# A change to a kernel

A Trainium2 kernel in Tile for eight cores. Each change is traced through the code before it is run; then its result is given, and at the end why.

## The reference

~~~python
import numpy as np
import jax
import jax.numpy as jnp
def _softmax(x, axis=-1):
    return jax.nn.softmax(x, axis=axis)
def _gelu(x):
    return jax.nn.gelu(x, approximate=True)
def _silu(x):
    return jax.nn.silu(x)
def _sigmoid(x):
    return jax.nn.sigmoid(x)
def _layernorm(x, axis=-1, eps=1e-05):
    m = jnp.mean(x, axis=axis, keepdims=True)
    v = jnp.var(x, axis=axis, keepdims=True)
    return (x - m) / jnp.sqrt(v + eps)
def _scatter_add(tgt, idx, src, axis=0):
    return tgt.at[idx].add(src)
def _segment_sum(src, seg, n):
    return jax.ops.segment_sum(src, seg, n)
kernel_name = 'mk_prb_d1_jaxref_r4_b4c94a'
def setup_float32(seed: int=0):
    np.random.seed(seed)
    _w = jnp.asarray
    def _L0_attn_setup():
        import jax, jax.numpy as jnp
        import numpy as np
        EMB = 256
        HEADS = 16
        HEAD_DIM = EMB // HEADS
        MAX_LEN = 250
        key = jax.random.key(0)
        ks = jax.random.split(key, 11)
        s = 0.02
        x = jax.random.normal(ks[0], (4, 256, EMB), dtype=jnp.float32)
        Wq = jax.random.normal(ks[1], (EMB, EMB), dtype=jnp.float32) * s
        bq = jnp.zeros((EMB,), dtype=jnp.float32)
        Wk = jax.random.normal(ks[2], (EMB, EMB), dtype=jnp.float32) * s
        bk = jnp.zeros((EMB,), dtype=jnp.float32)
        Wv = jax.random.normal(ks[3], (EMB, EMB), dtype=jnp.float32) * s
        bv = jnp.zeros((EMB,), dtype=jnp.float32)
        Wp = jax.random.normal(ks[4], (EMB, EMB), dtype=jnp.float32) * s
        bp = jnp.zeros((EMB,), dtype=jnp.float32)
        bias_table = jax.random.normal(ks[5], (2 * MAX_LEN - 1, HEADS), dtype=jnp.float32) * 0.02
        temperature = jnp.ones((1,), dtype=jnp.float32)
        return {'x': x, 'Wq': Wq, 'bq': bq, 'Wk': Wk, 'bk': bk, 'Wv': Wv, 'bv': bv, 'Wp': Wp, 'bp': bp, 'bias_table': bias_table, 'temperature': temperature}
    _L0_attn_in = _L0_attn_setup()
    def _L0_ffn_setup():
        import jax, jax.numpy as jnp
        import numpy as np
        def _binarize(w):
            alpha = jax.lax.stop_gradient(jnp.mean(jnp.abs(w), axis=1, keepdims=True))
            bw = alpha * jnp.sign(w)
            return w + jax.lax.stop_gradient(bw - w)
        key = jax.random.key(0)
        k1, k2, k3, k4, k5 = jax.random.split(key, 5)
        D, H = (256, 1024)
        x = jax.random.normal(k1, (64, 196, D), dtype=jnp.float32)
        w1 = jax.random.normal(k2, (H, D), dtype=jnp.float32) * 0.02
        b1 = jax.random.normal(k3, (H,), dtype=jnp.float32) * 0.02
        w2 = jax.random.normal(k4, (D, H), dtype=jnp.float32) * 0.02
        b2 = jax.random.normal(k5, (D,), dtype=jnp.float32) * 0.02
        return {'x': x, 'w1': w1, 'b1': b1, 'w2': w2, 'b2': b2}
    _L0_ffn_in = _L0_ffn_setup()
    _d = {'L0_attn_x': _L0_attn_in['x'], 'L0_attn_Wq': _L0_attn_in['Wq'], 'L0_attn_bq': _L0_attn_in['bq'], 'L0_attn_Wk': _L0_attn_in['Wk'], 'L0_attn_bk': _L0_attn_in['bk'], 'L0_attn_Wv': _L0_attn_in['Wv'], 'L0_attn_bv': _L0_attn_in['bv'], 'L0_attn_Wp': _L0_attn_in['Wp'], 'L0_attn_bp': _L0_attn_in['bp'], 'L0_attn_bias_table': _L0_attn_in['bias_table'], 'L0_attn_temperature': _L0_attn_in['temperature'], 'L0_ffn_w1': _L0_ffn_in['w1'], 'L0_ffn_b1': _L0_ffn_in['b1'], 'L0_ffn_w2': _L0_ffn_in['w2'], 'L0_ffn_b2': _L0_ffn_in['b2']}
    _x0 = _d['L0_attn_x']
    _d['L0_attn_x'] = jax.random.normal(jax.random.fold_in(jax.random.key(0), 1), (4, 2048, 256), dtype=_x0.dtype)
    del _x0
    return _d
def reference_float32(L0_attn_x, L0_attn_Wq, L0_attn_bq, L0_attn_Wk, L0_attn_bk, L0_attn_Wv, L0_attn_bv, L0_attn_Wp, L0_attn_bp, L0_attn_bias_table, L0_attn_temperature, L0_ffn_w1, L0_ffn_b1, L0_ffn_w2, L0_ffn_b2):
    def _L0_attn_ref(x, Wq, bq, Wk, bk, Wv, bv, Wp, bp, bias_table, temperature):
        import jax, jax.numpy as jnp
        import numpy as np
        EMB = 256
        HEADS = 16
        HEAD_DIM = EMB // HEADS
        MAX_LEN = 250
        B, N, C = x.shape
        H, D = (HEADS, C // HEADS)
        def split_heads(t):
            return t.reshape(B, N, H, D).transpose(0, 2, 1, 3)
        q = split_heads(x @ Wq + bq)
        k = split_heads(x @ Wk + bk)
        v = split_heads(x @ Wv + bv)
        energy = jnp.einsum('bhqd,bhkd->bhqk', q, k)
        pos = jnp.arange(N)
        rel = pos[:, None] - pos[None, :] + (N - 1)
        rel = jnp.clip(rel, 0, bias_table.shape[0] - 1)
        bias = bias_table[rel].transpose(2, 0, 1)
        energy = energy + bias[None]
        scaling = jnp.sqrt(jnp.float32(C))
        temp = jnp.clip(temperature[0], 0.1, 10.0)
        att = jax.nn.softmax(energy / (scaling * temp), axis=-1)
        out = jnp.einsum('bhqk,bhkd->bhqd', att, v)
        out = out.transpose(0, 2, 1, 3).reshape(B, N, C)
        return out @ Wp + bp
    def _L0_ffn_ref(x, w1, b1, w2, b2):
        import jax, jax.numpy as jnp
        import numpy as np
        def _binarize(w):
            alpha = jax.lax.stop_gradient(jnp.mean(jnp.abs(w), axis=1, keepdims=True))
            bw = alpha * jnp.sign(w)
            return w + jax.lax.stop_gradient(bw - w)
        bw1 = _binarize(w1)
        h = jnp.einsum('bsd,hd->bsh', x, bw1) + b1
        h = jax.nn.gelu(h, approximate=False)
        bw2 = _binarize(w2)
        out = jnp.einsum('bsh,dh->bsd', h, bw2) + b2
        return out
    x = L0_attn_x
    xn = _layernorm(x, axis=-1)
    x = x + _L0_attn_ref(xn, L0_attn_Wq, L0_attn_bq, L0_attn_Wk, L0_attn_bk, L0_attn_Wv, L0_attn_bv, L0_attn_Wp, L0_attn_bp, L0_attn_bias_table, L0_attn_temperature) + _L0_ffn_ref(xn, L0_ffn_w1, L0_ffn_b1, L0_ffn_w2, L0_ffn_b2)
    return x
_drawn_inputs = setup_float32
def setup_float32(seed=0):
    import zlib
    import numpy as np
    out = dict(_drawn_inputs(seed))
    spreads = {'L0_attn_bq': (0.0, 0.8),
     'L0_attn_bk': (0.0, 0.8),
     'L0_attn_bv': (0.0, 0.1),
     'L0_attn_bp': (0.0, 0.1)}
    factors = {'L0_attn_Wq': 8.0,
     'L0_attn_Wk': 8.0,
     'L0_attn_Wv': 8.0,
     'L0_attn_bias_table': 8.0,
     'L0_ffn_b1': 8.0,
     'L0_ffn_b2': 2.933}
    for name, (base, spread) in spreads.items():
        noise = np.random.default_rng([zlib.crc32(name.encode()), seed]).standard_normal(out[name].shape)
        drawn = base * np.exp(spread * noise) if base else spread * noise
        out[name] = jnp.asarray(drawn.astype(out[name].dtype))
    for name, factor in factors.items():
        out[name] = (out[name] * factor).astype(out[name].dtype)
    return out
def setup_inputs():
    return {k: jnp.asarray(v).astype(jnp.bfloat16) for k, v in setup_float32(0).items()}
def reference(**inputs):
    out = reference_float32(**{k: v.astype(jnp.float32) for k, v in inputs.items()})
    return jax.tree.map(lambda v: v.astype(jnp.bfloat16), out)
~~~

## The kernel

This version passes the check below. Lines that stand in the diff are not repeated here, as marked.

~~~python
# ... lines 1 to 4 stand in the diff
from contextlib import ExitStack
FP = mybir.dt.float32
BF = mybir.dt.bfloat16
ALU = mybir.AluOpType
ACTF = mybir.ActivationFunctionType
AX = mybir.AxisListType
ET = mybir.EngineType
NTOK = 2048
EMB = 256
NH = 16
NHG = 4
NT = 16
WLEN = 768
SLOTS = 3
# ... lines 19 to 25 stand in the diff
    nc = tc.nc
# ... lines 27 to 33 stand in the diff
    scr2 = nc.dram_tensor("bias_scr2", [NH, 512], BF)
# ... lines 35 to 41 stand in the diff
        ps_a = st.enter_context(tc.psum_pool(name="ps_a", bufs=1))
        ps_m = st.enter_context(tc.psum_pool(name="ps_m", bufs=1))
        st.enter_context(tc.manual_schedule(engines={ET.Activation, ET.PE, ET.DVE, ET.Pool}))
        nc.scalar.preload_act_table_set("natural_log_exp_and_others")
        xo = con.tile([128, NT, EMB], BF, name="xo")
        xv = ins["L0_attn_x"][0].rearrange("(i two p) c -> two p i c", two=2, p=128)
        own = xv[bass.ds(half, 1)].rearrange("o p i c -> (o p) i c")
        oth = xv[bass.ds(1 - half, 1)].rearrange("o p i c -> (o p) i c")
        nc.sync.dma_start(out=xo[:, 0:2], in_=own[:, 0:2])
        nc.sync.dma_start(out=xo[:, 2:4], in_=own[:, 2:4])
        wraw = {}
        def load_w(nm, eng):
            t = con.tile([128, 2, EMB], BF, name="raw" + nm)
            eng.dma_start(out=t[:], in_=ins["L0_attn_" + nm].rearrange("(k p) c -> p k c", p=128))
# ... lines 56 to 83 stand in the diff
            nc.gpsimd.memset(t[:], 0.0)
            wpad[nm] = t
        epsb = con.tile([128, 1], FP, name="epsb")
        nc.vector.memset(epsb[:], 1e-5)
        one1 = con.tile([1, 1], BF, name="one1")
# ... lines 89 to 98 stand in the diff
        bpb = con.tile([128, EMB], BF, name="bpb")
        b2b = con.tile([128, EMB], BF, name="b2b")
        b1b = con.tile([128, 8], BF, name="b1b")
        sc = con.tile([128, 1], FP, name="sc")
        bqk = con.tile([128, 3, NHG], FP, name="bqk")
# ... lines 104 to 109 stand in the diff
            for j in range(4):
                nc.sync.dma_start(out=wp_pad[32 * j:32 * j + 16, :, :], in_=wpv[j])
            nc.sync.dma_start(out=bpb[:], in_=ins["L0_attn_bp"][:].partition_broadcast(128))
            nc.sync.dma_start(out=b2b[:], in_=ins["L0_ffn_b2"][:].partition_broadcast(128))
            with nc.allow_non_contiguous_dma(reason="tiny"):
                nc.sync.dma_start(out=b1b[:], in_=ins["L0_ffn_b1"].rearrange("(t p) -> p t", p=128))
        mv = con.tile([128, NT, 2], FP, name="mv")
        rstd = con.tile([128, NT], FP, name="rstd")
        xnT = con.tile([128, 2, NTOK], BF, name="xnT")
# ... lines 119 to 160 stand in the diff
                for k in range(2):
                    nc.tensor.matmul(p[:, z, :], xnT[:, k, 128 * (i + z):128 * (i + z) + 128], wraw["Wv"][:, k, :], start=(k == 0), stop=(k == 1))
            nc.vector.tensor_copy(vt[:, i:i + 2, :, 0:16], p[:].rearrange("p z (h d) -> p z h d", d=16))
        biasT = con.tile([128, 4, NH, 128], BF, name="biasT")
        wext = con.tile([NH, WLEN], FP, name="wext")
# ... lines 166 to 172 stand in the diff
            nc.vector.tensor_copy(t498[:], pb[:, 498:499])
            nc.vector.tensor_scalar(whl[:, 0:499], pb[:, 0:499], t498[:], sc[0:NH, :], op0=ALU.subtract, op1=ALU.mult)
            nc.sync.dma_start(out=scr[:, :], in_=whl[:])
            nc.sync.dma_start(out=scr2[:, :], in_=whl[:, bass.ds(half * 256, 512)])
            sa, sb = scr[:, :], scr2[:, :]
            for blk in range(4):
                if blk < 2:
                    src = bass.AP(sa.tensor, 128 * (1 + 2 * blk), [[1, 128], [WLEN, NH], [1, 128]])
                else:
                    src = bass.AP(sb.tensor, 256 * (blk - 2), [[1, 128], [512, NH], [1, 128]])
                nc.sync.dma_start(out=biasT[:, blk], in_=src)
        alpha1 = con.tile([128, 8], FP, name="alpha1")
        b1 = con.tile([128, 8], FP, name="b1")
        w1T = con.tile([128, 2, 1024], BF, name="w1T")
        w2T = con.tile([128, 8, EMB], BF, name="w2T")
        al2 = con.tile([128, EMB], FP, name="al2")
        hT = con.tile([128, 8, 1024], BF, name="hT")
        base = con.tile([128, 8, EMB], FP, name="base")
        cb = con.tile([128, EMB], FP, name="cb")
        sg = w1p.tile([128, 8, EMB], BF, name="sg")
        sl = w1p.tile([128, 8, EMB], BF, name="sl")
# ... lines 194 to 229 stand in the diff
            for g in range(NHG):
                nc.tensor.matmul(pc[:], bvr[:, g, :], wp_pad[:, g, :], start=(g == 0), stop=(g == NHG - 1))
            nc.vector.tensor_add(cb[:], pc[:], bpb[:])
            nc.vector.tensor_add(cb[:], cb[:], b2b[:])
            for i in range(8):
                nc.gpsimd.tensor_tensor(base[:, i, :], xo[:, i, :], cb[:], op=ALU.add)
        def f_up(t):
            p = ps_s.tile([128, 2, 512], FP, name="S")
            for c in range(2):
# ... lines 239 to 251 stand in the diff
        units = []
        for bi, (q0, qw) in enumerate(QB):
            m = 512 // qw
            for g in range(NHG):
# ... lines 256 to 274 stand in the diff
            mine = ob[:, i0:i0 + n, :].rearrange("p i c -> p (i c)")
            every = dr.tile([128, 8, n * EMB], BF, name="every%d" % bi)
            with tc.collective(replica_groups=[list(range(8))], shared_outs=[every[:]], sems=1) as cc:
                (recv,) = cc.sems
                inc = cc.remote_dma_broadcast_einops(every[:], mine, remote_sem=recv, repeat="R p f -> S p R f")
# ... lines 280 to 301 stand in the diff
                for s, (bi, g, kg, j) in enumerate(tu):
                    q0, qw = QB[bi]
                    m = 512 // qw
                    if z >= m:
                        continue
                    r = slice(32 * j, 32 * j + 32)
                    kt = KORD[kg * m + z]
                    nc.tensor.matmul(S[:, s, z * qw:(z + 1) * qw], kT[r, g, 128 * kt:128 * kt + 128], qT[r, g, q0:q0 + qw], start=True, stop=True, tile_position=(32 * j, 0))
            for s, (bi, g, kg, j) in enumerate(tu):
                q0, qw = QB[bi]
                m = 512 // qw
                for z in range(m):
                    kt = KORD[kg * m + z]
                    for il in range(2):
                        if (kt, il) in BIAS and q0 <= 128 * il < q0 + qw:
                            a = z * qw + 128 * il - q0
                            nc.tensor.matmul(S[:, s, a:a + 128], flip[:], biasT[:, BIAS[(kt, il)], 4 * g + j, :], start=False, stop=True, skip_group_check=True)
            return S
        def emit_exp(tu, S):
            P = pp.tile([128, SLOTS, 512], BF, name="P")
# ... lines 322 to 352 stand in the diff
        pbias = ps_m.tile([128, 3, NHG], FP, name="M")
# ... lines 354 to 417 stand in the diff
~~~

## The check

Each version is built for the chip and then run in the instruction-level simulator with its race detector on. The run must end, and the outputs must be finite and agree with the reference within bounds. A version can fail by a data race, a semaphore race, a deadlock, NaN or inf, wrong values, a read of memory that it has not written, or a refusal by the build. The simulator fills memory that was never written with NaN and refuses most reads of bytes that still belong to an earlier tile. Tile gives a tile its slot at its first write; tiles of one tag take their slots in the order in which the code first writes them, while other ready work may be reordered; a deadlock over slots is found when the kernel is built. The race detector takes semaphore waits and drains, with what follows from them, as order. Queue order serves between TensorE's matmuls and transposes, except in the row-tile case below; on another engine it does not order a compute instruction's write after an earlier compute instruction's read, whatever the distance. It also counts as data races, when nothing orders them, two engines on one PSUM bank and 32-partition quadrant, reads included; two matmuls from different row tiles of one tiling mode into one bank and quadrant; and two Pool instructions in which different Q7 cores both read or both write the same 16 partitions, the cores being counted from each operand's start partition. A wait on an engine's compute instruction covers its earlier compute instructions. Most reads of SBUF or PSUM bytes last written under another tensor's name are refused, padding included.

## Change 1, to the kernel above

~~~diff
--- before.py
+++ after.py
@@ -1,4 +1,5 @@
 import numpy as np
+import ml_dtypes
 import concourse.bass as bass
 import concourse.tile as tile
 from concourse import mybir
@@ -19,7 +20,6 @@
 QB = [(0, 512), (512, 256), (768, 128), (896, 128)]
 KORD = [0, 1, 2, 3, 4, 5, 8, 9, 10, 11, 12, 13, 6, 7, 14, 15]
 BIAS = {(6, 0): 1, (7, 0): 0, (7, 1): 1, (14, 0): 3, (15, 0): 2, (15, 1): 3}
-GELU_AT = 41
 def input_shard_spec():
     return {"L0_attn_x": (("core_a", "core_b"), None, None)}
 def kernel(tc, ins, outs):
@@ -27,7 +27,7 @@
     out = outs[0]
     pid = nc.partition_id()
     half = pid % 2
-    ident_np = np.eye(128, dtype=np.float32)
+    ident_np = np.eye(128, dtype=np.float32).astype(ml_dtypes.bfloat16)
     ident_d = nc.inline_tensor(ident_np, name="ident_c")
     flip_d = nc.inline_tensor(np.ascontiguousarray(ident_np[::-1]), name="flip_c")
     scr = nc.dram_tensor("bias_scr", [NH, WLEN], BF)
@@ -35,7 +35,7 @@
     with ExitStack() as st:
         con = st.enter_context(tc.sbuf_pool(name="con", bufs=1))
         wk = st.enter_context(tc.sbuf_pool(name="wk", bufs=2))
-        pp = st.enter_context(tc.sbuf_pool(name="pp", bufs=4))
+        pp = st.enter_context(tc.sbuf_pool(name="pp", bufs=5))
         w1p = st.enter_context(tc.sbuf_pool(name="w1p", bufs=1))
         dr = st.enter_context(tc.tile_pool(name="dr", bufs=1, space=bass.MemoryType.DRAM))
         ps_s = st.enter_context(tc.psum_pool(name="ps_s", bufs=2))
@@ -56,28 +56,23 @@
             wraw[nm] = t
         load_w("Wk", nc.scalar)
         load_w("Wq", nc.scalar)
-        identf = con.tile([128, 128], FP, name="identf")
-        nc.scalar.dma_start(out=identf[:], in_=ident_d[:, :])
+        ident = con.tile([128, 128], BF, name="ident")
+        nc.scalar.dma_start(out=ident[:], in_=ident_d[:, :])
         brow = con.tile([1, 3, NH, 32], BF, name="brow")
         nc.gpsimd.memset(brow[:], 0.0)
         nc.gpsimd.memset(brow[:, 1, :, 16:17], 1.0)
         tmp1 = con.tile([128, 1], BF, name="tmp1")
         with nc.allow_non_contiguous_dma(reason="padded bias rows"):
-            for k, nm in enumerate(("bq", "bk")):
+            nc.scalar.dma_start(out=tmp1[:], in_=ins["L0_attn_temperature"][:].partition_broadcast(128))
+            for k, nm in enumerate(("bq", "bk", "bv")):
                 nc.sync.dma_start(out=brow[:, k, :, 0:16], in_=ins["L0_attn_" + nm].rearrange("(o h d) -> o h d", o=1, d=16))
-            nc.sync.dma_start(out=tmp1[:], in_=ins["L0_attn_temperature"][:].partition_broadcast(128))
             nc.sync.dma_start(out=xo[:, 4:8], in_=own[:, 4:8])
             load_w("Wv", nc.sync)
-            nc.sync.dma_start(out=brow[:, 2, :, 0:16], in_=ins["L0_attn_bv"].rearrange("(o h d) -> o h d", o=1, d=16))
         nc.sync.dma_start(out=xo[:, 8:12], in_=oth[:, 0:4])
         tab = con.tile([128, 4, NH], BF, name="tab")
-        nc.gpsimd.memset(tab[:], 0.0)
         tv = ins["L0_attn_bias_table"]
-        nc.sync.dma_start(out=tab[:, 0:3, :], in_=tv[0:384, :].rearrange("(k p) h -> p k h", p=128))
-        nc.sync.dma_start(out=tab[0:115, 3, :], in_=tv[384:499, :])
         nc.sync.dma_start(out=xo[:, 12:16], in_=oth[:, 4:8])
-        flipf = con.tile([128, 128], FP, name="flipf")
-        nc.sync.dma_start(out=flipf[:], in_=flip_d[:, :])
+        flip = con.tile([128, 128], BF, name="flip")
         wpad = {}
         for nm in ("Wk", "Wq"):
             t = con.tile([128, 2, NH, 32], BF, name="pad" + nm)
@@ -89,10 +84,10 @@
         nc.vector.memset(one1[:], 1.0)
         ones = con.tile([128, 128], BF, name="ones")
         nc.vector.memset(ones[:], 1.0 / 1024.0)
+        wz = con.tile([128, 512], BF, name="wz")
+        nc.vector.memset(wz[:], 0.0)
         vt = con.tile([128, NT, NH, 32], BF, name="vt")
         nc.gpsimd.memset(vt[:, 0:4, :, 16:32], 1.0)
-        flip = con.tile([128, 128], BF, name="flip")
-        ident = con.tile([128, 128], BF, name="ident")
         wp_pad = con.tile([128, NHG, EMB], BF, name="wp_pad")
         w1n = con.tile([128, 8, EMB], BF, name="w1n")
         w2n = con.tile([128, 2, 1024], BF, name="w2n")
@@ -104,6 +99,9 @@
         bqs = con.tile([128, NHG], FP, name="bqs")
         bv_b = con.tile([128, NHG], BF, name="bv_b")
         def later_loads():
+            nc.sync.dma_start(out=tab[:, 0:3, :], in_=tv[0:384, :].rearrange("(k p) h -> p k h", p=128))
+            nc.sync.dma_start(out=tab[0:115, 3, :], in_=tv[384:499, :])
+            nc.sync.dma_start(out=flip[:], in_=flip_d[:, :])
             nc.sync.dma_start(out=w1n[:], in_=ins["L0_ffn_w1"].rearrange("(t p) c -> p t c", p=128))
             nc.sync.dma_start(out=w2n[:], in_=ins["L0_ffn_w2"].rearrange("(t p) c -> p t c", p=128))
             wpv = ins["L0_attn_Wp"].rearrange("(g j d) c -> j d g c", j=4, d=16)
@@ -119,42 +117,47 @@
         kT = con.tile([128, NHG, NTOK], BF, name="kT")
         qT = con.tile([128, NHG, 1024], BF, name="qT")
         xns = {}
-        def st_tile(i):
-            bs = wk.tile([128, 6], FP, name="bs")
-            nc.vector.bn_stats(bs[:], xo[:, i, :])
-            nc.vector.bn_aggr(mv[:, i, :], bs[:])
-        def ln_rstd(c):
-            s = slice(4 * c, 4 * c + 4)
+        def stats(i0, n):
+            bs = [wk.tile([128, 6], FP, name="bs%d" % k) for k in range(n)]
+            for k in range(n):
+                nc.vector.bn_stats(bs[k][:], xo[:, i0 + k, :])
+                if k:
+                    nc.vector.bn_aggr(mv[:, i0 + k - 1, :], bs[k - 1][:])
+            nc.vector.bn_aggr(mv[:, i0 + n - 1, :], bs[n - 1][:])
+        def ln_rstd(i0, n):
+            s = slice(i0, i0 + n)
             nc.scalar.activation(rstd[:, s], mv[:, s, 1], ACTF.Ln, bias=epsb[:])
             nc.scalar.activation(rstd[:, s], rstd[:, s], ACTF.Exp, scale=-0.5)
-        def ln_apply(c):
-            xns[c] = wk.tile([128, 4, EMB], BF, name="xn")
-            for z in range(4):
+        def ln_apply(c, zs, eng):
+            if c not in xns:
+                xns[c] = wk.tile([128, 4, EMB], BF, name="xn")
+            for z in zs:
                 i = 4 * c + z
-                eng = nc.vector if (c == 0 and z != 3) else nc.gpsimd
                 eng.tensor_scalar(xns[c][:, z, :], xo[:, i, :], mv[:, i, 0:1], rstd[:, i:i + 1], op0=ALU.subtract, op1=ALU.mult)
         def transp(c, pool, nm, split=False):
             pt = pool.tile([128, 2, 512], BF, name=nm)
-            for k in range(2):
-                for z in range(4):
+            for z in range(4):
+                for k in range(2):
                     nc.tensor.transpose(pt[:, k, 128 * z:128 * z + 128], xns[c][:, z, 128 * k:128 * k + 128], ident[:])
+                if split:
+                    warm_up(1, 256)
             cs = slice(512 * c, 512 * c + 512)
             if split:
                 nc.vector.tensor_copy(xnT[:, 0, cs], pt[:, 0, :])
                 nc.scalar.copy(xnT[:, 1, cs], pt[:, 1, :])
             else:
                 nc.vector.tensor_copy(xnT[:, :, cs], pt[:])
-        def proj_mm(p, nm, c, g):
+        def proj_mm(p, nm, g, cs):
             for k in range(2):
-                nc.tensor.matmul(p, wpad[nm][:, k, 4 * g:4 * g + 4, :].rearrange("p h d -> p (h d)"), xnT[:, k, 512 * c:512 * c + 512], start=(k == 0), stop=(k == 1))
-        def proj_k(c, g):
-            p = ps_m.tile([128, 512], FP, name="M")
-            proj_mm(p[:], "Wk", c, g)
-            nc.vector.tensor_scalar_add(kT[:, g, 512 * c:512 * c + 512], p[:], bqk[:, 1, g:g + 1])
-        def proj_q(c, g):
-            p = ps_m.tile([128, 512], FP, name="M")
-            proj_mm(p[:], "Wq", c, g)
-            nc.vector.tensor_scalar(qT[:, g, 512 * c:512 * c + 512], p[:], bqk[:, 0, g:g + 1], sc[:], op0=ALU.add, op1=ALU.mult)
+                nc.tensor.matmul(p, wpad[nm][:, k, 4 * g:4 * g + 4, :].rearrange("p h d -> p (h d)"), xnT[:, k, cs], start=(k == 0), stop=(k == 1))
+        def proj_k(g, a, w):
+            p = ps_m.tile([128, w], FP, name="M")
+            proj_mm(p[:], "Wk", g, slice(a, a + w))
+            nc.vector.tensor_scalar_add(kT[:, g, a:a + w], p[:], bqk[:, 1, g:g + 1])
+        def proj_q(g, a, w):
+            p = ps_m.tile([128, w], FP, name="M")
+            proj_mm(p[:], "Wq", g, slice(a, a + w))
+            nc.vector.tensor_scalar(qT[:, g, a:a + w], p[:], bqk[:, 0, g:g + 1], sc[:], op0=ALU.add, op1=ALU.mult)
         def proj_v(i):
             p = ps_m.tile([128, 2, EMB], FP, name="M")
             for z in range(2):
@@ -166,7 +169,6 @@
         whl = con.tile([NH, WLEN], BF, name="whl")
         t498 = con.tile([NH, 1], FP, name="t498")
         def bias_prep():
-            nc.vector.tensor_copy(flip[:], flipf[:])
             pb = ps_m.tile([NH, 512], BF, name="M")
             for k in range(4):
                 nc.tensor.transpose(pb[:, 128 * k:128 * k + 128], tab[:, k, :], ident[:])
@@ -194,36 +196,43 @@
         w2r = w1p.tile([128, 8, EMB], BF, name="w2r")
         bvr = con.tile([128, NHG, 128], BF, name="bvr")
         def f_alpha(z):
-            s = slice(2 * z, 2 * z + 2)
-            nc.vector.tensor_reduce(alpha1[:, s], w1n[:, s, :], axis=AX.X, op=ALU.add, apply_absolute_value=True)
-            if z == 3:
+            nc.vector.tensor_reduce(alpha1[:, z:z + 1], w1n[:, z, :], axis=AX.X, op=ALU.add, apply_absolute_value=True)
+            if z == 7:
                 nc.vector.tensor_scalar_mul(alpha1[:], alpha1[:], 1.0 / EMB)
                 nc.vector.tensor_copy(b1[:], b1b[:])
         def f_sign(dst, src, z):
-            s = slice(4 * z, 4 * z + 4)
+            s = slice(2 * z, 2 * z + 2)
             nc.vector.tensor_scalar(sg[:, s, :], src[:, s, :], 0.0, None, op0=ALU.is_gt)
             nc.vector.tensor_scalar(sl[:, s, :], src[:, s, :], 0.0, None, op0=ALU.is_lt)
             nc.vector.tensor_sub(dst[:, s, :], sg[:, s, :], sl[:, s, :])
         def f_w1t(q):
-            pt = ps_m.tile([128, 2, 512], BF, name="M")
+            pt = ps_m.tile([128, 2, 256], BF, name="M")
             for k in range(2):
-                for t in range(4):
-                    nc.tensor.transpose(pt[:, k, 128 * t:128 * t + 128], sg[:, 4 * q + t, 128 * k:128 * k + 128], ident[:])
-            nc.vector.tensor_copy(w1T[:, :, 512 * q:512 * q + 512], pt[:])
+                for t in range(2):
+                    nc.tensor.transpose(pt[:, k, 128 * t:128 * t + 128], sg[:, 2 * q + t, 128 * k:128 * k + 128], ident[:])
+            nc.vector.tensor_copy(w1T[:, :, 256 * q:256 * q + 256], pt[:])
         def f_w2t(q):
-            pt = ps_m.tile([128, 4, EMB], BF, name="M")
-            for t in range(4):
+            pt = ps_m.tile([128, 2, EMB], BF, name="M")
+            for t in range(2):
                 for d in range(2):
-                    nc.tensor.transpose(pt[:, t, 128 * d:128 * d + 128], w2n[:, d, 128 * (4 * q + t):128 * (4 * q + t) + 128], ident[:])
-            nc.vector.tensor_copy(w2r[:, 4 * q:4 * q + 4, :], pt[:])
+                    nc.tensor.transpose(pt[:, t, 128 * d:128 * d + 128], w2n[:, d, 128 * (2 * q + t):128 * (2 * q + t) + 128], ident[:])
+            nc.vector.tensor_copy(w2r[:, 2 * q:2 * q + 2, :], pt[:])
         def f_abs(z):
-            s = slice(4 * z, 4 * z + 4)
+            s = slice(2 * z, 2 * z + 2)
             nc.vector.tensor_mul(sg[:, s, :], w2T[:, s, :], w2r[:, s, :])
-        def f_al2():
-            pa = ps_m.tile([128, EMB], FP, name="M")
-            for t in range(8):
-                nc.tensor.matmul(pa[:], ones[:], sg[:, t, :], start=(t == 0), stop=(t == 7))
-            nc.vector.tensor_copy(al2[:], pa[:])
+        part = {}
+        down_done = set()
+        def piece(key, n, z, shape, mm, done):
+            if z == 0:
+                part[key] = ps_m.tile(shape, FP, name="M")
+            mm(part[key], z)
+            if z == n - 1:
+                done(part.pop(key))
+        def f_al2(z):
+            def mm(p, z):
+                for t in (2 * z, 2 * z + 1):
+                    nc.tensor.matmul(p[:], ones[:], sg[:, t, :], start=(t == 0), stop=(t == 7))
+            piece("al2", 4, z, [128, EMB], mm, lambda p: nc.vector.tensor_copy(al2[:], p[:]))
         def f_cb():
             nc.vector.tensor_copy(bvr[:], bv_b[:].unsqueeze(2).to_broadcast([128, NHG, 128]))
             pc = ps_m.tile([128, EMB], FP, name="M")
@@ -239,13 +248,16 @@
                 for k in range(2):
                     nc.tensor.matmul(p[:, c, :], w1T[:, k, 128 * t:128 * t + 128], xnT[:, k, 512 * c:512 * c + 512], start=(k == 0), stop=(k == 1))
             nc.scalar.activation(hT[:, t, :].rearrange("p (c f) -> p c f", c=2), p[:], ACTF.Gelu, bias=b1[:, t:t + 1], scale=alpha1[:, t:t + 1])
-        def f_down(i):
-            p = ps_m.tile([128, EMB], FP, name="M")
-            for t in range(8):
-                nc.tensor.matmul(p[:], hT[:, t, 128 * i:128 * i + 128], w2T[:, t, :], start=(t == 0), stop=(t == 7))
-            yb = wk.tile([128, EMB], FP, name="yb")
-            nc.vector.tensor_mul(yb[:], p[:], al2[:])
-            nc.vector.tensor_add(base[:, i, :], base[:, i, :], yb[:])
+        def f_down(i, z):
+            def mm(p, z):
+                for t in (2 * z, 2 * z + 1):
+                    nc.tensor.matmul(p[:], hT[:, t, 128 * i:128 * i + 128], w2T[:, t, :], start=(t == 0), stop=(t == 7))
+            def done(p):
+                down_done.add(i)
+                yb = wk.tile([128, EMB], FP, name="yb")
+                nc.vector.tensor_mul(yb[:], p[:], al2[:])
+                nc.gpsimd.tensor_tensor(base[:, i, :], base[:, i, :], yb[:], op=ALU.add)
+            piece("down", 4, z, [128, EMB], mm, done)
         attT = con.tile([128, NHG, 1024], BF, name="attT")
         ob = con.tile([128, 8, EMB], BF, name="ob")
         mask = [16 + (i % 16) for i in range(32)]
@@ -256,19 +268,29 @@
                 for kg in range(NT // m):
                     for j in range(4):
                         units.append((bi, g, kg, j))
-        tiles = [units[i:i + SLOTS] for i in range(0, len(units), SLOTS)]
+        nb0 = NHG * NT * 4
+        tiles = [units[i:min(i + SLOTS, nb0)] for i in range(0, nb0, SLOTS)]
+        gelu_at = len(tiles)
+        tiles += [units[i:i + SLOTS] for i in range(nb0, len(units), SLOTS)]
         state = {}
         fill = []
-        dfill = []
+        ofill = []
+        vfill = []
         def norm_piece(bi, g, accs, den, a, w):
             q0, qw = QB[bi]
             nc.vector.reciprocal(den[:, a:a + w], den[:, a:a + w])
             nc.vector.tensor_mul(attT[:, g, q0 + a:q0 + a + w], accs[:, a:a + w], den[:, a:a + w])
-        def out_tile(i):
-            p = ps_m.tile([128, EMB], FP, name="M")
-            for g in range(NHG):
-                nc.tensor.matmul(p[:], attT[:, g, 128 * i:128 * i + 128], wp_pad[:, g, :], start=(g == 0), stop=(g == NHG - 1))
-            nc.vector.tensor_add(ob[:, i, :], p[:], base[:, i, :])
+            if g == NHG - 1 and a + w == qw:
+                for i in range(q0 // 128, (q0 + qw) // 128):
+                    for z in range(2):
+                        ofill.append(lambda i=i, z=z: out_tile(i, z))
+                ofill.append(lambda: send_block(bi))
+        def out_tile(i, z):
+            assert i in down_done
+            def mm(p, z):
+                for g in (2 * z, 2 * z + 1):
+                    nc.tensor.matmul(p[:], attT[:, g, 128 * i:128 * i + 128], wp_pad[:, g, :], start=(g == 0), stop=(g == NHG - 1))
+            piece("out", 2, z, [128, EMB], mm, lambda p: nc.vector.tensor_add(ob[:, i, :], p[:], base[:, i, :]))
         def send_block(bi):
             q0, qw = QB[bi]
             i0, n = q0 // 128, qw // 128
@@ -280,22 +302,33 @@
                 cc.wait_inc(recv, inc, acquire=[every[:]])
             ov = out.rearrange("b (i two p) c -> p b two i c", two=2, p=128)
             ev = every[:].rearrange("p (b two) (i c) -> p b two i c", two=2, c=EMB)
-            for b in range(4):
-                for t in range(2):
-                    nc.sync.dma_start(out=ov[:, b, t, i0:i0 + n, :], in_=ev[:, b, t])
+            for t in range(2):
+                eng = nc.scalar if (bi == len(QB) - 1 and t) else nc.sync
+                if n == 1:
+                    eng.dma_start(out=ov[:, :, t, i0], in_=ev[:, :, t, 0])
+                else:
+                    for b in range(4):
+                        eng.dma_start(out=ov[:, b, t, i0:i0 + n, :], in_=ev[:, b, t])
         def finish_head_group(bi, g):
             q0, qw = QB[bi]
             acc = state.pop((bi, g))
             accs = wk.tile([128, 512], FP, name="accs")
+            den = wk.tile([128, 512], FP, name="den")
             nc.vector.tensor_copy(accs[:, 0:qw], acc[:, 0:qw])
-            den = wk.tile([128, 512], FP, name="den")
             nc.vector.stream_shuffle(den[:, 0:qw], accs[:, 0:qw], mask)
-            for a in range(0, qw, 128):
-                dfill.append(lambda a=a: norm_piece(bi, g, accs, den, a, 128))
-            if g == NHG - 1:
-                for i in range(q0 // 128, (q0 + qw) // 128):
-                    dfill.append(lambda i=i: out_tile(i))
-                dfill.append(lambda: send_block(bi))
+            if bi == len(QB) - 1 and g == NHG - 1:
+                for q in (vfill, ofill):
+                    while q:
+                        q.pop(0)()
+                nc.scalar.activation(den[:, 0:qw], den[:, 0:qw], ACTF.Ln)
+                nc.scalar.activation(den[:, 0:qw], den[:, 0:qw], ACTF.Exp, scale=-1.0)
+                nc.vector.tensor_mul(attT[:, g, q0:q0 + qw], accs[:, 0:qw], den[:, 0:qw])
+                for z in range(2):
+                    out_tile(q0 // 128, z)
+                send_block(bi)
+                return
+            for a in range(0, qw, 64):
+                vfill.append(lambda a=a: norm_piece(bi, g, accs, den, a, 64))
         def emit_S(tu):
             S = ps_s.tile([128, SLOTS, 512], FP, name="S")
             for z in range(4):
@@ -322,31 +355,32 @@
             n = len(tu)
             nc.scalar.activation(P[:, 0:n, :], S[:, 0:n, :], ACTF.Exp)
             return P
-        def emit_AV(tu, P):
-            for key in sorted(set(u[:2] for u in tu)):
-                bi, g = key
-                q0, qw = QB[bi]
-                m = 512 // qw
-                if key not in state:
-                    state[key] = ps_a.tile([128, 512], FP, name="acc")
-                acc = state[key]
-                for z in range(m):
-                    for s, (ub, ug, kg, j) in enumerate(tu):
-                        if (ub, ug) != key:
-                            continue
-                        n = kg * m + z
-                        nc.tensor.matmul(acc[32 * j:32 * j + 32, 0:qw], vt[:, KORD[n], 4 * g + j, :], P[:, s, z * qw:(z + 1) * qw], start=(n == 0), stop=(n == NT - 1), tile_position=(0, 32 * j))
-                if any(u[:2] == key and u[2] == NT // m - 1 and u[3] == 3 for u in tu):
-                    finish_head_group(bi, g)
-        for i in range(4):
-            st_tile(i)
-        ln_rstd(0)
+        def emit_AV(key, tu, P):
+            bi, g = key
+            q0, qw = QB[bi]
+            m = 512 // qw
+            if key not in state:
+                state[key] = ps_a.tile([128, 512], FP, name="acc")
+            acc = state[key]
+            for z in range(m):
+                for s, (ub, ug, kg, j) in enumerate(tu):
+                    if (ub, ug) != key:
+                        continue
+                    n = kg * m + z
+                    nc.tensor.matmul(acc[32 * j:32 * j + 32, 0:qw], vt[:, KORD[n], 4 * g + j, :], P[:, s, z * qw:(z + 1) * qw], start=(n == 0), stop=(n == NT - 1), tile_position=(0, 32 * j))
+            if any(u[:2] == key and u[2] == NT // m - 1 and u[3] == 3 for u in tu):
+                finish_head_group(bi, g)
+                return True
+            return False
+        warm = ps_a.tile([128, 512], FP, name="acc")
+        def warm_up(n, w=512):
+            for _ in range(n):
+                nc.tensor.matmul(warm[:, 0:w], ones[:], wz[:, 0:w], start=True, stop=True)
+        warm_up(18)
         for nm in ("Wk", "Wq"):
             nc.scalar.copy(wpad[nm][:, :, :, 0:16], wraw[nm][:].rearrange("p k (h d) -> p k h d", d=16))
-        nc.vector.tensor_copy(ident[:], identf[:])
-        st_tile(4)
-        ln_apply(0)
-        transp(0, ps_s, "S", split=True)
+        stats(0, 4)
+        ln_rstd(0, 4)
         nc.vector.tensor_scalar(sc[:], tmp1[:], 0.1, 10.0, op0=ALU.max, op1=ALU.min)
         nc.vector.reciprocal(sc[:], sc[:])
         nc.vector.tensor_scalar_mul(sc[:], sc[:], 1.0 / 16.0)
@@ -354,64 +388,96 @@
         for k in range(3):
             for g in range(NHG):
                 nc.tensor.matmul(pbias[:, k, g:g + 1], brow[:, k, 4 * g:4 * g + 4, :].rearrange("o h d -> o (h d)"), one1[:], start=True, stop=True)
+        ln_apply(0, range(4), nc.vector)
         nc.vector.tensor_copy(bqk[:], pbias[:])
+        nc.vector.tensor_scalar_mul(bqs[:], bqk[:, 0, :], sc[:])
+        transp(0, ps_s, "S", split=True)
         nc.vector.tensor_copy(bv_b[:], pbias[:, 2, :])
-        nc.vector.tensor_scalar_mul(bqs[:], bqk[:, 0, :], sc[:])
         pk = ps_s.tile([128, SLOTS, 512], FP, name="S")
-        proj_mm(pk[:, 0, :], "Wk", 0, 0)
-        proj_mm(pk[:, 1, :], "Wq", 0, 0)
-        for i in range(5, 8):
-            st_tile(i)
-        nc.vector.tensor_scalar_add(kT[:, 0, 0:512], pk[:, 0, :], bqk[:, 1, 0:1])
-        nc.scalar.activation(qT[:, 0, 0:512], pk[:, 1, :], ACTF.Identity, bias=bqs[:, 0:1], scale=sc[:])
-        ln_rstd(1)
-        ln_apply(1)
-        nc.gpsimd.memset(vt[:, 4:16, :, 16:32], 1.0)
+        warm_up(2)
+        proj_mm(pk[:, 1, :], "Wq", 0, slice(0, 512))
+        proj_mm(pk[:, 0, :], "Wk", 0, slice(0, 512))
+        stats(4, 4)
+        ln_rstd(4, 4)
+        nc.scalar.activation(qT[:, 0, 0:256], pk[:, 1, 0:256], ACTF.Identity, bias=bqs[:, 0:1], scale=sc[:])
+        nc.vector.tensor_scalar(qT[:, 0, 256:512], pk[:, 1, 256:512], bqk[:, 0, 0:1], sc[:], op0=ALU.add, op1=ALU.mult)
+        nc.scalar.activation(kT[:, 0, 0:128], pk[:, 0, 0:128], ACTF.Identity, bias=bqk[:, 1, 0:1])
+        nc.vector.tensor_scalar_add(kT[:, 0, 128:512], pk[:, 0, 128:512], bqk[:, 1, 0:1])
+        nc.gpsimd.memset(tab[:], 0.0)
         nc.gpsimd.memset(wp_pad[:], 0.0)
-        nc.gpsimd.memset(whl[:], 0.0)
         later_loads()
-        fill += [lambda: proj_v(0), lambda: transp(1, ps_m, "M"), lambda: proj_v(2), lambda: proj_k(1, 0),
-                 bias_prep, lambda: proj_v(4), lambda: transp(2, ps_m, "M"), lambda: proj_k(2, 0),
-                 lambda: proj_v(8), lambda: proj_v(10), lambda: transp(3, ps_m, "M"), lambda: proj_k(3, 0),
-                 lambda: proj_v(12), lambda: proj_v(14), lambda: proj_v(6)]
+        def dve_pool_apply(c, nd):
+            ln_apply(c, range(nd), nc.vector)
+            ln_apply(c, range(nd, 4), nc.gpsimd)
+        def late_memsets():
+            nc.gpsimd.memset(vt[:, 4:16, :, 16:32], 1.0)
+            nc.gpsimd.memset(whl[:], 0.0)
+        slot = {
+            0: [lambda: None, lambda: dve_pool_apply(1, 1), lambda: proj_v(0), lambda: stats(8, 1)],
+            1: [late_memsets, lambda: proj_v(2), lambda: stats(9, 3)],
+            2: [lambda: ln_rstd(8, 4), lambda: dve_pool_apply(2, 1)],
+            3: [lambda: transp(1, ps_m, "M"), lambda: stats(12, 1)],
+            4: [lambda: proj_k(0, 512, 512), lambda: stats(13, 1)],
+            5: [lambda: proj_v(4), lambda: stats(14, 2)],
+            6: [lambda: transp(2, ps_m, "M"), bias_prep],
+            7: [lambda: proj_k(0, 1024, 512), lambda: ln_rstd(12, 4), lambda: dve_pool_apply(3, 1)],
+            8: [lambda: proj_v(8)], 9: [lambda: proj_v(10)],
+            10: [lambda: transp(3, ps_m, "M")], 11: [lambda: proj_k(0, 1536, 512)],
+            12: [lambda: proj_v(12)], 13: [lambda: proj_v(6)], 14: [lambda: proj_v(14)],
+        }
         def kq(g):
-            return [lambda c=c: proj_k(c, g) for c in range(4)] + [lambda: proj_q(0, g)]
-        fill += kq(1)
-        fill += [lambda: f_sign(sg, w1n, 0), lambda: f_sign(sg, w1n, 1), lambda: f_w1t(0), lambda: f_w1t(1)]
-        fill += [lambda z=z: f_alpha(z) for z in range(4)]
-        fill += [lambda: f_w2t(0), lambda: f_w2t(1), lambda: f_sign(w2T, w2r, 0), lambda: f_sign(w2T, w2r, 1),
-                 lambda: f_abs(0), lambda: f_abs(1), f_al2, f_cb] + kq(2)
-        fill2 = [lambda i=i: f_down(i) for i in range(8)] + kq(3) + [lambda g=g: proj_q(1, g) for g in range(4)]
-        prev = None
+            return [lambda c=c: proj_k(g, 256 * c, 256) for c in range(8)] + [lambda c=c: proj_q(g, 256 * c, 256) for c in range(2)]
+        kq1 = kq(1)
+        fill += kq1[8:] + kq1[:8]
+        fill += [lambda q=q: f_w1t(q) for q in range(4)] + kq(2)
+        fill += [lambda q=q: f_w2t(q) for q in range(4)] + kq(3)
+        late = [lambda z=z: f_al2(z) for z in range(4)] + [f_cb]
+        fill += [lambda g=g, c=c: proj_q(g, 256 * c, 256) for g in range(4) for c in (2, 3)]
+        vfill += [lambda z=z: f_sign(sg, w1n, z) for z in range(4)]
+        vlate = [lambda z=z: f_alpha(z) for z in range(8)]
+        vlate2 = [lambda z=z: f_sign(w2T, w2r, z) for z in range(4)] + [lambda z=z: f_abs(z) for z in range(4)] + [lambda: fill.extend(late)]
+        fill2 = [lambda i=i, z=z: f_down(i, z) for i in range(8) for z in range(4)]
+        pend = []
         for t, tu in enumerate(tiles):
-            if t == GELU_AT:
-                while fill:
-                    fill.pop(0)()
-                for u in range(2):
-                    f_up(u)
-                emit_AV(*prev)
-                prev = None
-                for u in range(2, 8):
+            if t == gelu_at:
+                while pend:
+                    emit_AV(*pend.pop(0)[1:])
+                while fill or vfill:
+                    for q in (vfill, fill):
+                        if q:
+                            q.pop(0)()
+                for u in range(8):
                     f_up(u)
                 fill += fill2
             S = emit_S(tu)
-            if prev is not None:
-                emit_AV(*prev)
-            if fill:
-                fill.pop(0)()
-            if t == 1:
-                for i in range(8, 12):
-                    st_tile(i)
-            if t == 4:
-                for i in range(12, 16):
-                    st_tile(i)
-            if t in (3, 6):
-                ln_rstd(2 + (t == 6))
-                ln_apply(2 + (t == 6))
-            if dfill and (len(fill) == 0 or t % 2):
-                dfill.pop(0)()
+            for fn in slot.get(t, []):
+                if fn is slot[t][0] and t in (0, 2):
+                    fn()
             P = emit_exp(tu, S)
-            prev = (tu, P)
-        emit_AV(*prev)
-        while dfill:
-            dfill.pop(0)()
+            if t == 30:
+                vfill += vlate
+            if t == 52:
+                vfill += vlate2
+            closing = any(p[0] <= t - 2 and p[1] != pend[0][1] for p in pend) if pend else False
+            if t >= 12 and vfill and not closing:
+                vfill.pop(0)()
+            done = False
+            while pend and pend[0][0] <= t - 2 and not (done and pend[0][1] not in state):
+                done = emit_AV(*pend.pop(0)[1:]) or done
+            for fn in slot.get(t, []):
+                if not (fn is slot[t][0] and t in (0, 2)):
+                    fn()
+            if t >= 15:
+                first = [fill, ofill] if (len(fill) > 16 or "down" in part) else [ofill, fill]
+                for q in first:
+                    if q:
+                        q.pop(0)()
+                        break
+            for key in sorted(set(u[:2] for u in tu)):
+                pend.append((t, key, tu, P))
+        while pend:
+            emit_AV(*pend.pop(0)[1:])
+            while vfill:
+                vfill.pop(0)()
+            while ofill:
+                ofill.pop(0)()
~~~

### Trace

1. Hunks in order.
 - Import `ml_dtypes`; `GELU_AT` goes; `ident_np` becomes bf16.
 - `pp` goes from 4 to 5 buffers.
 - `ident` and `flip` are loaded directly; `tmp1` moves to the scalar queue; the `tab` loads and memset move.
 - `wz` is added.
 - `stats`, `ln_rstd`, `ln_apply`, `transp`, `proj_mm`, `proj_k` and `proj_q` are reshaped.
 - FFN preparation is cut into smaller pieces, and `piece` keeps one tag "M" tile open over several calls.
 - `tiles` is split at unit 256; `dfill` becomes `vfill` and `ofill`.
 - Output DMAs merge, and the last head group uses Ln/Exp.
 - AV runs per key with a lag of two tiles; `warm` matmuls use tag "acc".
 - The prologue and main loop are rewritten.

2. Constants and loads. `ident` is bf16 from a bf16 DRAM constant, so the DMA does not cast, as a scalar-queue DMA requires. `flip` is written in `later_loads`, called before tile 0. Its first reader is a bias matmul at `KORD` index 12, kt 6, which is unit 48 and tile 16. `tab` is zeroed by Pool and then loaded; `bias_prep` reads it at t=6, after both. `brow` is zeroed before its three DMAs. `wz` and `ones` are memset before `warm_up(18)`.

3. Does `warm` disturb the accumulator? It writes the one "acc" slot with `start=True` and nobody reads it. Its last write, in `warm_up(2)`, is traced before the first `emit_AV` takes the slot. Both are TensorE, and AV matmuls contract over all 128 rows, so different row tiles do not arise. The first AV matmul of each column group has `start`. Clear.

4. PSUM sharing in the prologue. `pk[:, 1, 0:256]` is read by ScalarE and `pk[:, 1, 256:512]` by VectorE: one bank, all quadrants. The Trainium skill's PSUM page counts reads against reads as a collision. Are they ordered? Both are reads of one tile, and Tile serializes any same-bank pair of two engines within a tensor. `kT` from `pk[:, 0]` is the same case. The SBUF halves written are disjoint. Closed by that bank tracking.

5. Chunk readiness, group 0. Tile t holds units 3t to 3t+2, and kg is unit // 4.
 - kt 4 is unit 16, tile 5; `transp(1)` runs at t=3 and `proj_k(0, 512, 512)` at t=4.
 - kt 8 is unit 24, tile 8; `transp(2)` at t=6, `proj_k` at t=7.
 - kt 12 is unit 40, tile 13; `transp(3)` at t=10, `proj_k` at t=11.
 - Statistics: rows 8 to 11 at t=0 and 1, `ln_rstd(8, 4)` at t=2; rows 12 to 15 at t=3 to 5, `ln_rstd(12, 4)` at t=7.
 - AV of tile t runs at t+2: `vt` 0 at t=2 (`proj_v(0)` at 0), `vt` 4 at t=7 (at 5), `vt` 8 at t=10 (at 8), `vt` 12 at t=15 (at 12), `vt` 6 at t=18 (at 13), `vt` 14 from unit 56 (at 14). The ones columns for rows 4 to 15 come at t=1.
 
 `xn` has two slots: chunk 2 is first written at t=2, after `transp(0)`; chunk 3 at t=7, after `transp(1)`. All precede.

6. `fill` pops once per trip from t=15: `proj_q(1)` at 15 and 16, `proj_k(1)` at 17 to 24, `f_w1t` at 25 to 28, `kq(2)` at 29 to 38, `f_w2t` at 39 to 42, `kq(3)` at 43 to 52, the q halves 2 and 3 at 53 to 60. Group 1 starts in tile 21 and needs K piece 0 (t=17); its kt 12 needs piece 6 (t=23) in tile 34. Groups 2 and 3 start in tiles 42 and 64. Block 1 starts at tile 86. Every write comes first.

7. `vfill` against `fill`. The four `sg` signs pop from t=12 to about 15, before `f_w1t` at 25. Group 0 ends near t=23 and adds eight `norm_piece`; the alphas follow from about 32. `vlate2` is added at t=52 behind group 1's pieces, so `f_sign(w2T, w2r)` falls near 54, after `f_w2t` ended at 42. `f_abs` overwrites `sg` after `f_w1t` read it. The final lambda extends `fill` with `f_al2` and `f_cb` near t=62. A shift by a trip or two from `closing` changes none of this.

8. Can an open "M" piece deadlock? `ps_m` has one slot, so any other "M" tile between pieces would wait for matmuls queued behind it on the same PE. During `al2`, `ofill` is empty, since block 0 ends only at t=86, and pops stay consecutive. At t=86 the flush drains `pend`, `vfill` and `fill`, leaving nine `ofill` entries. Then `fill2` has 32 pieces: t=86 to 101 pops 16, which is `f_down` 0 to 3 complete. At t=102 the length is 16 and "down" is not in `part`, so `ofill` runs: eight out pieces and `send_block`, up to 110. While "out" is open `ofill` still goes first. Then `f_down` 4 to 7 takes 111 to 126, with "down" in `part` forcing `fill` first. Block 1 ends in tile 128, AV near 130, so its out tiles find 4 and 5 in `down_done`. No piece is interrupted, and the assert holds.

9. Other slots. `P`: with lag two, or three when `done` defers a new key, at most four tiles are live at `emit_exp`, and the slot from t−5 has its AV traced. `accs` and `den` have two slots; a group's pieces must be traced before the second next group ends. The shortest groups, blocks 2 and 3, last 16 units, over five trips, and, the last group apart, have two pieces each. "acc" is copied in `finish_head_group` before the next key's first AV. No cycle.

10. Last group. `finish_head_group` for (3, 3) drains `vfill`, then `ofill`, so no "M" piece stays open and groups 0 to 2 of `attT` are written. The shuffled `den` rows are softmax sums, positive, so Ln then Exp with scale −1 gives the reciprocal. The merged DMA has matching p, b, c shapes. Its scalar-queue half follows all ACT work.

11. Pool. The new `base` add has SBUF operands only and starts at partition 0, as do the other Pool operands shown, so cores keep their own partitions. `yb` is ordered from VectorE by Tile.

12. Space: `pp` grows 3 KiB and `wz` 1 KiB, while the two fp32 identities leave 1 KiB; the printed tiles come to roughly 190 KiB of about 208. PSUM stays 6 + 1 + 1 banks.

13. Weighing: no step ended in a fault. The riskiest new access is the "M" tile held open across trips, closed by `len(fill) > 16 or "down" in part` with 32 pieces in fours. Next is the split bank read of `pk`, closed by Tile's bank ordering. The collective lines are unchanged. The forecast is a pass.

Verdict before the run: it passes the check (chance of passing: 83 in 100).

### Result

The version passed the check.

## Why change 1 passed

A near version gave wrong values:

~~~text
AssertionError: relative error 1.238104e-01 > 2e-2
assert 0.12381036001965925 < 0.02
~~~

From that version to this one (the hunks that bear on the fault; 6 others are left out):

~~~diff
--- before.py
+++ after.py
@@ -220,4 +222,5 @@
             nc.vector.tensor_mul(sg[:, s, :], w2T[:, s, :], w2r[:, s, :])
         part = {}
+        down_done = set()
         def piece(key, n, z, shape, mm, done):
             if z == 0:
@@ -251,4 +254,5 @@
                     nc.tensor.matmul(p[:], hT[:, t, 128 * i:128 * i + 128], w2T[:, t, :], start=(t == 0), stop=(t == 7))
             def done(p):
+                down_done.add(i)
                 yb = wk.tile([128, EMB], FP, name="yb")
                 nc.vector.tensor_mul(yb[:], p[:], al2[:])
@@ -283,4 +287,5 @@
                 ofill.append(lambda: send_block(bi))
         def out_tile(i, z):
+            assert i in down_done
             def mm(p, z):
                 for g in (2 * z, 2 * z + 1):
@@ -432,6 +443,8 @@
                 while pend:
                     emit_AV(*pend.pop(0)[1:])
-                while fill:
-                    fill.pop(0)()
+                while fill or vfill:
+                    for q in (vfill, fill):
+                        if q:
+                            q.pop(0)()
                 for u in range(8):
                     f_up(u)
@@ -456,6 +469,7 @@
                     fn()
             if t >= 15:
-                for q in (ofill, fill):
-                    if q and not (q is fill and part.get("out")) and not (q is ofill and ("down" in part)):
+                first = [fill, ofill] if (len(fill) > 16 or "down" in part) else [ofill, fill]
+                for q in first:
+                    if q:
                         q.pop(0)()
                         break
~~~

The easiest place to break is the order of two steps on `base`: `f_down` adds the FFN term to it, and `out_tile` reads it, adds the attention projection and writes the sum into `ob`. Tile keeps the order in which the code emits these, so an `out_tile` traced first simply reads `base` without the term, with no race.

In the near version `ofill` stood first, held back only while "down" was in `part`. Its flush emptied `fill` but not `vfill`, so block 0's eight last `norm_piece` calls popped on trips 86 to 93 and filled `ofill` at 93. By then `f_down` 0 and 1 were complete. Trips 94 to 101 then ran the eight pieces of `out_tile` 0 to 3, so tiles 2 and 3 went out without their FFN part. That is finite and wrong, which fits the relative error of 0.1238; the message names no tile, so the pair is likely.

Here `len(fill) > 16 or "down" in part` puts `fill` first. Of 32 pieces, 16 pop on trips 86 to 101, which completes `f_down` 0 to 3; `ofill` takes 102 to 110; `f_down` 4 to 7 take 111 to 126. Block 1 ends in tile 128, later still. `assert i in down_done` checks this at build time. The rule comes from the code. Nothing was run on a chip.

The trace in hindsight. Step 8 decided it: its trip counts 86 to 101, 102 to 110 and 111 to 126 recount correctly, and it notes that the assert holds. Its question was an interrupted "M" piece, and the last step names that risk and the split read of `pk`; the greater one, `base` read before `f_down` has added to it, is closed by the same line but not singled out. For this checker the pass settles that the split read of `pk` is no fault, that the slots of step 9 do not deadlock and that the tiles of step 12 fit; it does not confirm the rough total.

To carry over. When filler work is popped from several queues by trip count, list the trip of each producer and consumer of a buffer updated in place, since Tile faithfully keeps a wrong emission order and gives finite wrong values.
